# A change to a kernel

A Trainium2 kernel in raw Bass. Each change is traced through the code before it is run; then its result is given, and at the end why.

## The inputs

The reference program's inputs, by name, type and shape:

~~~text
r_bottom_mlp_out: float32 [2048, 128]
ids: int32 [2048, 27]
tbl_0: float32 [1000, 128]
tbl_1: float32 [12500, 128]
tbl_2: float32 [1000, 128]
tbl_3: float32 [1000, 128]
tbl_4: float32 [125000, 128]
tbl_5: float32 [1000, 128]
tbl_6: float32 [1250, 128]
tbl_7: float32 [1250, 128]
tbl_8: float32 [1000, 128]
tbl_9: float32 [1250, 128]
tbl_10: float32 [1000, 128]
tbl_11: float32 [12500, 128]
tbl_12: float32 [1000, 128]
tbl_13: float32 [12500, 128]
tbl_14: float32 [1000, 128]
tbl_15: float32 [1250, 128]
tbl_16: float32 [1250, 128]
tbl_17: float32 [1000, 128]
tbl_18: float32 [1000, 128]
tbl_19: float32 [12500, 128]
tbl_20: float32 [1250, 128]
tbl_21: float32 [1250, 128]
tbl_22: float32 [1250, 128]
tbl_23: float32 [12500, 128]
tbl_24: float32 [1000, 128]
tbl_25: float32 [1250, 128]
tbl_26: float32 [1000, 128]
W_top1: float32 [607, 512]
b_top1: float32 [512]
W_top2: float32 [512, 256]
b_top2: float32 [256]
W_top3: float32 [256, 1]
~~~

## The kernel

This version passes the check below. Parts that the changes do not touch are left out, as marked.

~~~python
import concourse.bass as bass
from concourse import mybir
from contextlib import ExitStack
BATCH, FEATURES, D = 2048, 27, 128
SMALL_VOCAB = 1000
ONEHOT_TABLES = 12
BLOCK, HALF, TILE = 512, 256, 128
BLOCKS, HALVES, TILES = BATCH // BLOCK, BATCH // HALF, BLOCK // TILE
FIRST, LAST, END = 0, BLOCKS - 1, HALVES - 1
PAD = 32
GROUP = 4
J = HALF // GROUP
PG = FEATURES - 1
PAIRS = FEATURES * PG // 2
CHUNK_AT = (0, 120, 231, 351)
CHUNKS = tuple(b - a for a, b in zip(CHUNK_AT, CHUNK_AT[1:]))
CHUNK = max(CHUNKS)
H1, H2 = 512, 256
HIGH, LOW = 0, 1
def is_at(i, h):
    return isinstance(i, int) and i == h
def slots(vocabs):
    onehot = [f for f in range(FEATURES) if vocabs[f] == SMALL_VOCAB][:ONEHOT_TABLES]
    gathered = [f for f in range(FEATURES) if f not in onehot]
    return gathered, onehot
def pair_rows(order):
    rows = []
    for f in range(1, FEATURES):
        for g in range(f):
            a, b = max(order[f], order[g]), min(order[f], order[g])
            rows.append(D + a * (a - 1) // 2 + b)
    return rows
def pair_reads():
    reads = []
    for n in range(PG):
        at = n * (n + 1) // 2
        c = [at < edge for edge in CHUNK_AT[1:]].index(True)
        cuts = (0, 16, n + 1) if n + 1 in (17, 19, 23) else (0, n + 1)
        for a, b in zip(cuts, cuts[1:]):
            reads.append((n, c, at - CHUNK_AT[c] + a, a, b))
    return reads
def dlrm_tower(nc, bottom, ids, ids_onehot, tables, w_bottom_a, w_pairs, w_bottom_b, b1, w2, b2, w3, scratch, out):
    fp32, fp32r, i32 = mybir.dt.float32, mybir.dt.float32r, mybir.dt.int32
    ALU = mybir.AluOpType
    ACT = mybir.ActivationFunctionType
    gathered, onehot = slots([t.shape[0] for t in tables])
    NG, NO = len(gathered), len(onehot)
    VB = 8
    VP = SMALL_VOCAB // VB
    VP_A = VP // 16 * 16
    FQ = 4
    TQ = (NG + FQ - 1) // FQ
    ID_SLOTS = 3
    HOT_SLOTS = 4
    PIECES = 4
    PIECE = BLOCK // PIECES
    PER_SLOT = NO // ID_SLOTS
    assert TQ == 4 and VP <= 128 and NO == 12
    HOTS = NO * VB
    HOTS_INSIDE = HOTS - NO
# ... lines 61 to 68 left out
    BUILDS = len(plan)
    BUILD_BANKS, GRAM_BANKS = 2, 4
    banks = [use[1] % BUILD_BANKS if use[0] == "hot" else
             BUILD_BANKS + use[2] % GRAM_BANKS if use[1] < 3 else (use[2] + NO) % BUILD_BANKS for use in plan]
    def bank_slots(u):
        return range(u * FQ, min((u + 1) * FQ, NG))
    def nth(*use):
        return plan.index(use)
    def used_count(i, a):
        return HOTS_INSIDE * i + a - a // VB + 1
    JT = TILE // GROUP
    DUO = GROUP // 2
    STRIP = DUO * PAD
    GB = JT // 4
    TILE_GRAMS = 2
    GRAMS = TILE_GRAMS * TILES
    GM = STRIP + DUO * FEATURES - 1
    EB = JT // 2
    GR = (GROUP - 1) * PAD + PG
    RB = 4
    RG = (PG + RB - 1) // RB
    M1, M2 = H1 // 128, H2 // 128
    reads = pair_reads()
    READS = len(reads)
    CHUNK_READS = [len([r for r in reads if r[1] == c]) for c in range(3)]
    DENSE = M1 + M2 + 1
    TAIL = RG + 3
    ctx = ExitStack()
    with ctx:
        def sb(name, shape, dt):
            return ctx.enter_context(nc.sbuf_tensor(name, shape, dt))
        def sem(name):
            return ctx.enter_context(nc.semaphore(name))
        def here():
            return (nc.sbuf_base + 31) // 32 * 32
        def over(name, shape, dt, at):
            return nc.alloc_sbuf_tensor_at(name, shape, dt, offset=at)
        WORD = 4
        embT_at = here()
# ... lines 108 to 110 left out
        raw = [over(f"raw{q}", [128, VB * D], fp32, table_at + (2 * q + LOW) * VB * D * WORD) for q in range(NO)]
        hot_at = here()
        hot = sb("hot", [128, HOT_SLOTS, BLOCK], fp32r)
        botT_at = here()
        botT = sb("botT", [128, 2, HALF], fp32r)
        bot = over("bot", [128, HALF], fp32, botT_at + LOW * HALF * WORD)
        pairT_at = here()
        pairT = sb("pairT", [CHUNK, 2, 3, HALF], fp32r)
        pairX = over("pairX", [CHUNK, 3, HALF], fp32, pairT_at + LOW * 3 * HALF * WORD)
        h2 = over("h2", [128, M2, HALF], fp32, pairT_at)
        h1_at = here()
        h1 = sb("h1", [128, M1, HALF], fp32)
        y = over("y", [1, HALF], fp32, h1_at)
        gram_at = here()
        gram = sb("gram", [GM, DUO, PG, JT], fp32)
        gram_end = over("gram_end", [GR, PG, J], fp32, gram_at)
        w1b_more = over("w1b_more", [128, H1], fp32, gram_at)
        w1p_at = here()
        w1p = sb("w1p", [CHUNK, 2, 3, H1], fp32r)
        w1p_raw = over("w1p_raw", [CHUNK, 3, H1], fp32, w1p_at + LOW * 3 * H1 * WORD)
        w1b_at = here()
        w1b = sb("w1b", [128, 2, H1], fp32r)
        w1b_raw = over("w1b_raw", [128, H1], fp32, w1b_at + LOW * H1 * WORD)
        w2s = sb("w2s", [128, M1, H2], fp32)
        w3s = sb("w3s", [128, M2], fp32)
        b1s = sb("b1s", [128, M1], fp32)
# ... lines 137 to 140 left out
        vocab_i = sb("vocab_i", [128, 1], i32)
        vocab = sb("vocab", [128, 1], fp32)
        ident = sb("ident", [128, 128], fp32)
        end_botT = over("end_botT", [128, 2, HALF], fp32r, hot_at)
        end_bot = over("end_bot", [128, HALF], fp32, hot_at + LOW * HALF * WORD)
        KIB = 1024
        packed = over("packed", [J, GROUP, PAIRS], fp32, embT_at)
        end_pairT = over("end_pairT", [CHUNK, 2, 3, HALF], fp32r, embT_at + 6 * KIB)
        end_h1 = over("end_h1", [128, M1, HALF], fp32, embT_at + 12 * KIB)
        end_h2 = over("end_h2", [128, M2, HALF], fp32, embT_at + 16 * KIB)
        end_y = over("end_y", [1, HALF], fp32, embT_at + 18 * KIB)
        ps_build = [ctx.enter_context(nc.psum_tensor(f"ps_build{i}", [128, 512], fp32)) for i in range(BUILD_BANKS)]
        ps_gram = [ctx.enter_context(nc.psum_tensor(f"ps_gram{i}", [128, 1024], fp32)) for i in range(2)]
        ps_dense = [ctx.enter_context(nc.psum_tensor(f"ps_dense{i}", [128, 512], fp32)) for i in range(2)]
        consts_made = sem("consts_made")
        weights_in = sem("weights_in")
# ... lines 157 to 160 left out
        bot_in = sem("bot_in")
        gram_out = sem("gram_out")
        pairs_in = [sem(f"pairs_in{c}") for c in range(3)]
        table_high = sem("table_high")
        table_low = sem("table_low")
        w1b_added = sem("w1b_added")
        weights_high = sem("weights_high")
        weights_low = sem("weights_low")
        loads_begun = sem("loads_begun")
        gathers_begun = sem("gathers_begun")
        gather_sent = sem("gather_sent")
# ... lines 172 to 176 left out
        gram_dve = sem("gram_dve")
        gram_act = sem("gram_act")
        densed = sem("densed")
        bot_high = sem("bot_high")
        bot_low = sem("bot_low")
        pair_high = sem("pair_high")
        pair_low = sem("pair_low")
        h1_made = sem("h1_made")
        dense_act = sem("dense_act")
        end_bot_in = sem("end_bot_in")
        end_bot_high = sem("end_bot_high")
        end_bot_low = sem("end_bot_low")
        end_densed = sem("end_densed")
        end_pair_high = sem("end_pair_high")
        end_pair_low = sem("end_pair_low")
        end_h1_made = sem("end_h1_made")
        end_act = sem("end_act")
        pack_dve = sem("pack_dve")
# ... lines 195 to 198 left out
        WEIGHT_LOADS = 7
        TILE_OUT = 16 * GROUP
        def gram_piece(b):
            src = gram_banks[b][0:GM, 0:GB * DUO * PG].rearrange("p (g c) -> p c g", g=GB)
            return gram.rearrange("p k n j -> p (k n) j")[:, :, b * GB:(b + 1) * GB], src
        def end_piece(t, b):
            src = gram_banks[2 * t + b][0:GR, 0:EB * PG].rearrange("p (g n) -> p n g", n=PG)
            return gram_end[:, :, t * JT + b * EB:t * JT + (b + 1) * EB], src
        gram_banks = [b[:, h * 512:(h + 1) * 512] for b in ps_gram for h in (0, 1)]
        end_ring = gram_banks + ps_build
        def build_at(s):
            return (ps_build + gram_banks)[banks[s]]
        def dense_at(w):
            return ps_dense[w % 2]
        def end_at(w):
            return end_ring[w % len(end_ring)]
        def pack_pieces(u):
            for n in range(u * RB, min((u + 1) * RB, PG)):
                f = n + 1
                at = f * (f - 1) // 2
                src = end_at(u)[0:J, (n % RB) * 128:(n % RB + 1) * 128]
                yield packed[0:J, :, at:at + f], src.rearrange("p (k g) -> p k g", k=GROUP)[:, :, 0:f]
        block = ctx.enter_context(nc.Block())
        @block.sync
        def _(sp):
            def load_idx(s, t0, t1):
                src = ids.rearrange("(t p) f -> p t f", p=TILE)
                sp.dma_start(idx[:, t0:t1, :], src[:, t0:t1, :]).then_inc(idx_in[s], 16)
            def load_ids(n):
                src = ids_onehot[n:n + 1, 0:BLOCK]
                sp.dma_start(id_raw[:, n % ID_SLOTS, :], src.broadcast_to([128, BLOCK])).then_inc(id_in[n % ID_SLOTS], 16)
            def load_id_piece(i, n, p):
                if p == 0:
                    ids_free(i, n)
                src = ids_onehot[n:n + 1, i * BLOCK + p * PIECE:i * BLOCK + (p + 1) * PIECE]
                dst = id_raw[:, n % ID_SLOTS, p * PIECE:(p + 1) * PIECE]
                sp.dma_start(dst, src.broadcast_to([128, PIECE])).then_inc(id_in[n % ID_SLOTS], 16)
            def pace(i, g):
                if g < (TILES - 1) * NG or i < LAST:
                    sp.wait_ge(gather_sent, NG * (TILES * i + 1) + g + 1)
            def load_table(q):
                src = tables[onehot[q]].rearrange("(p v) d -> p (v d)", v=VB)
                sp.dma_start(raw[q][0:VP_A, :], src[0:VP_A, :]).then_inc(raw_in[q], 16)
                sp.dma_start(raw[q][VP_A:VP, :], src[VP_A:VP, :]).then_inc(raw_in[q], 16)
            def ids_free(i, n):
                h, m = (i, n - ID_SLOTS) if n >= ID_SLOTS else (i - 1, [m for m in range(NO) if m % ID_SLOTS == n][-1])
                sp.wait_ge(hot_made, HOTS * h + VB * (m + 1))
                sp.sem_inc(loads_begun, 1)
            def dense_free(h):
                if not is_at(h, 0):
                    sp.wait_ge(densed, DENSE * (h - 1) + M1)
            def load_bottom(h, at):
                dense_free(h)
                sp.sem_inc(loads_begun, 1)
                sp.dma_start(bot[:, :], bottom[:, bass.ds(at, HALF)]).then_inc(bot_in, 16)
            def write_gram(i, t):
                sp.wait_ge(gram_dve, GRAMS * i + TILE_GRAMS * (t + 1))
                sp.wait_ge(gram_act, GRAMS * i + TILE_GRAMS * (t + 1))
                sp.sem_inc(loads_begun, 1)
                for k in range(GROUP):
                    row = k // DUO * STRIP + k % DUO * FEATURES
                    src = gram[row:row + PG, k % DUO, :, :].rearrange("p n j -> p (n j)")
                    sp.dma_start(scratch[t * GROUP + k, :, :, :].rearrange("r n j -> r (n j)"), src).then_inc(gram_out, 16)
            def pairs_written(i, half):
                sp.wait_ge(gram_out, TILE_OUT * (TILES * i + 2 * half + 2))
                sp.sem_inc(loads_begun, 1)
            def read_pairs(half, s):
                src = scratch[half * 2 * GROUP:(half + 1) * 2 * GROUP, :, :, :].rearrange("g r n j -> r g n j")
                n, c, p, a, b = reads[s]
                sp.dma_start(pairX[p:p + b - a, c, :].rearrange("p (g j) -> p g j", j=JT),
                             src[a:b, :, n, :]).then_inc(pairs_in[c], 16)
            def store(h, at, src=y):
                sp.wait_ge(dense_act, (M2 + 1) * (h + 1))
                sp.sem_inc(loads_begun, 1)
                sp.dma_start(out[bass.ds(at, HALF), :].rearrange("b o -> o b"), src[:, :]).then_inc(out_done, 16)
            def one_block(i, at, more=True):
                a, b = 2 * i - 2, 2 * i - 1
                later = [(n, p) for n in range(ID_SLOTS, NO) for p in range(PIECES)]
                load_bottom(a, at - BLOCK)
                pairs_written(i - 1, 0)
                for s in range(READS):
                    pace(i, 7 * s // 8)
                    read_pairs(0, s)
                    load_id_piece(i, *later[s])
                for n, p in later[READS:]:
                    load_id_piece(i, n, p)
                load_bottom(b, at - HALF)
                pairs_written(i - 1, 1)
                for s in range(READS):
                    pace(i, 34 + 4 * s // 7)
                    read_pairs(1, s)
                store(a, at - BLOCK)
                for t in range(TILES if more else 2):
                    write_gram(i, t)
                    if more and t < ID_SLOTS:
                        for p in range(PIECES):
                            load_id_piece(i + 1, t, p)
# ... lines 296 to 331 left out
        def _(pool):
            nc.gpsimd.iota(vocab_i[:, :], pattern=[[1, 1]], base=0, channel_multiplier=VB).then_inc(consts_made, 1)
            nc.gpsimd.memset(ident[:, :], 0.0).then_inc(consts_made, 1)
            pool.wait_ge(consts_made, 2)
            nc.gpsimd.affine_select(out=ident[:, :], in_=ident[:, :], compare_op=ALU.not_equal, fill=1.0, base=0,
                                    pattern=[[-1, 128]], channel_multiplier=1).then_inc(consts_made, 1)
            def gather(i, t):
                for u in range(TQ):
                    h, before = (i, t - 2) if t >= 2 else (i - 1, t + 2)
                    if h >= 0:
                        pool.wait_ge(built, BUILDS * h + nth("rows", before, u) + 1)
                    pool.sem_inc(gathers_begun, 1)
                    for s in bank_slots(u):
                        f = gathered[s]
                        nc.gpsimd.indirect_dma_start(
                            rows[:, t % 2, s * D:(s + 1) * D], None, tables[f],
                            bass.IndirectOffsetOnAxis(idx[:, TILES * i + t, f:f + 1], 0)).then_inc(rows_in[t % 2][u], 16)
                        pool.sem_inc(gather_sent, 1)
            pool.wait_ge(idx_in[0], 16)
            gather(0, 0)
            pool.wait_ge(idx_in[1], 16)
            for t in range(1, TILES):
                gather(0, t)
            for i in range(1, BLOCKS):
                for t in range(TILES):
                    gather(i, t)
        @block.vector
        def _(dve):
            def low_part(dst, whole, high):
                return nc.vector.tensor_tensor(dst, whole, high.bitcast(fp32), ALU.subtract)
            def split_table(q):
                dve.wait_ge(table_high, q + 1)
                low_part(table[0:VP, q, LOW, :], raw[q][0:VP, :], table[0:VP, q, HIGH, :]).then_inc(table_low, 1)
            def make_hot(i, a):
                n, v = a // VB, a % VB
                s = n % ID_SLOTS
                shifted = id_raw[0:VP, s, :].bitcast(fp32)
                if v == 0:
                    use = n // ID_SLOTS + 1
                    dve.wait_ge(id_in[s], 16 * (use if i == FIRST else PER_SLOT + PIECES * (PER_SLOT * (i - 1) + use)))
                    nc.vector.tensor_scalar(shifted, id_raw[0:VP, s, :], vocab[0:VP, 0:1], None,
                                            ALU.subtract).then_inc(id_shifted, 1)
                    dve.wait_ge(id_shifted, NO * i + n + 1)
                if a >= HOT_SLOTS or not is_at(i, FIRST):
                    h, used = (i, a - HOT_SLOTS) if a >= HOT_SLOTS else (i - 1, a - HOT_SLOTS + HOTS)
                    if used % VB == VB - 1:
                        dve.wait_ge(built, BUILDS * h + nth("hot", used // VB) + 1)
                    else:
                        dve.wait_ge(hot_used, used_count(h, used))
                nc.vector.tensor_scalar(hot[0:VP, a % HOT_SLOTS, :], shifted, float(v), None,
                                        ALU.is_equal).then_inc(hot_made, 1)
            def empty_gram(i, t):
                if not (is_at(i, FIRST) and t == 0):
                    dve.wait_ge(gram_out, TILE_OUT * (TILES * i + t))
                for n in range(2):
                    dve.wait_ge(grammed[0], GRAMS * i + TILE_GRAMS * t + n + 1)
                    nc.vector.tensor_copy(*gram_piece(2 * n + 0)).then_inc(gram_dve, 1)
            def empty_end(t):
                if t == 0:
                    dve.wait_ge(gram_out, TILE_OUT * (TILES * LAST + 2))
                dve.wait_ge(grammed[0], GRAMS * LAST + 2 * TILE_GRAMS + t + 1)
                nc.vector.tensor_copy(*end_piece(t, 0)).then_inc(gram_dve, 1)
            def bottom_low(h):
                dve.wait_ge(bot_high, h + 1)
                low_part(botT[:, LOW, :], bot[:, :], botT[:, HIGH, :]).then_inc(bot_low, 1)
            def pairs_low(h):
                for c in range(3):
                    n = CHUNKS[c]
                    dve.wait_ge(pair_high, 3 * h + c + 1)
                    low_part(pairT[0:n, LOW, c, :], pairX[0:n, c, :], pairT[0:n, HIGH, c, :]).then_inc(pair_low, 1)
            def split_weights():
                dve.wait_ge(weights_in, 16 * WEIGHT_LOADS)
                nc.vector.tensor_tensor(w1b_raw[:, :], w1b_raw[:, :], w1b_more[:, :], ALU.add).then_inc(w1b_added, 1)
                dve.wait_ge(weights_high, 1)
                low_part(w1p[:, LOW, :, :], w1p_raw[:, :, :], w1p[:, HIGH, :, :]).then_inc(weights_low, 1)
                dve.wait_ge(weights_high, 2)
                low_part(w1b[:, LOW, :], w1b_raw[:, :], w1b[:, HIGH, :]).then_inc(weights_low, 1)
            def grams(i):
                empty_gram(i, 0)
                if i > FIRST:
                    bottom_low(2 * i - 1)
                    pairs_low(2 * i - 1)
                empty_gram(i, 1)
                make_hot(i + 1, 0)
                make_hot(i + 1, 1)
                empty_gram(i, 2)
                make_hot(i + 1, 2)
                make_hot(i + 1, 3)
                empty_gram(i, 3)
            def hots(i):
                for a in range(HOT_SLOTS, HOTS):
                    make_hot(i, a)
                    if a == VB * 9 - 1:
                        bottom_low(2 * i - 2)
                        pairs_low(2 * i - 2)
            dve.wait_ge(consts_made, 1)
            nc.vector.tensor_copy(vocab[:, :], vocab_i[:, :]).then_inc(dve_step, 1)
            dve.wait_ge(dve_step, 1)
            split_table(0)
            for n in range(NO):
                for v in range(VB):
                    make_hot(FIRST, n * VB + v)
                    if v == 3 and n + 1 < NO:
                        split_table(n + 1)
            split_weights()
            grams(FIRST)
            for i in range(1, LAST):
                hots(i)
                grams(i)
            hots(LAST)
            empty_gram(LAST, 0)
            bottom_low(2 * LAST - 1)
            pairs_low(2 * LAST - 1)
            empty_gram(LAST, 1)
            empty_end(0)
            dve.wait_ge(end_bot_high, 1)
            low_part(end_botT[:, LOW, :], end_bot[:, :], end_botT[:, HIGH, :]).then_inc(end_bot_low, 1)
            empty_end(1)
            for u in range(0, RG, 2):
                dve.wait_ge(end_densed, u + 1)
                for dst, src in pack_pieces(u):
                    last = nc.vector.tensor_copy(dst, src)
                last.then_inc(pack_dve, 1)
            for c in range(3):
                n = CHUNKS[c]
                dve.wait_ge(end_pair_high, c + 1)
                low_part(end_pairT[0:n, LOW, c, :], end_at(RG + c)[0:n, 0:HALF],
                         end_pairT[0:n, HIGH, c, :]).then_inc(end_pair_low, 1)
            bottom_low(END - 1)
            pairs_low(END - 1)
        @block.scalar
        def _(act):
            def load_weights():
                for dst, src in ((w1b_raw[:, :], w_bottom_a), (w1b_more[:, :], w_bottom_b),
                                 (w1p_raw[:, :, :], w_pairs.rearrange("(c p) h -> p c h", c=3)),
                                 (w2s[:, :, :], w2.rearrange("(c p) h -> p c h", p=128)),
                                 (w3s[:, :], w3), (b1s[:, :], b1), (b2s[:, :], b2)):
                    act.dma_start(dst, src).then_inc(weights_in, 16)
            def split_table(q):
                act.wait_ge(raw_in[q], 32)
                nc.scalar.copy(table[0:VP, q, HIGH, :], raw[q][0:VP, :]).then_inc(table_high, 1)
            def split_weights():
                act.wait_ge(weights_in, 16 * WEIGHT_LOADS)
                nc.scalar.copy(w1p[:, HIGH, :, :], w1p_raw[:, :, :]).then_inc(weights_high, 1)
                act.wait_ge(w1b_added, 1)
                nc.scalar.copy(w1b[:, HIGH, :], w1b_raw[:, :]).then_inc(weights_high, 1)
            def emb_hot(i, n):
                s = nth("hot", n)
                act.wait_ge(built, BUILDS * i + s + 1)
                nc.scalar.copy(embT[:, :, NG + n], build_at(s)[:, :]).then_inc(emb_done, 1)
            def emb_rows(i, t, u):
                s = nth("rows", t, u)
                n = len(bank_slots(u))
                act.wait_ge(built, BUILDS * i + s + 1)
                src = build_at(s)[:, 0:n * 128].rearrange("p (f b) -> p b f", f=n)
                nc.scalar.copy(embT[:, t * TILE:(t + 1) * TILE, u * FQ:u * FQ + n], src).then_inc(emb_done, 1)
            def empty_gram(i, t):
                if not (is_at(i, FIRST) and t == 0):
                    act.wait_ge(gram_out, TILE_OUT * (TILES * i + t))
                for n in range(2):
                    act.wait_ge(grammed[1], GRAMS * i + TILE_GRAMS * t + n + 1)
                    nc.scalar.copy(*gram_piece(2 * n + 1)).then_inc(gram_act, 1)
            def empty_end(t):
                if t == 0:
                    act.wait_ge(gram_out, TILE_OUT * (TILES * LAST + 2))
                act.wait_ge(grammed[1], GRAMS * LAST + 2 * TILE_GRAMS + t + 1)
                nc.scalar.copy(*end_piece(t, 1)).then_inc(gram_act, 1)
            def bottom_high(h):
                act.wait_ge(bot_in, 16 * (h + 1))
                nc.scalar.copy(botT[:, HIGH, :], bot[:, :]).then_inc(bot_high, 1)
            def pairs_high(h):
                for c in range(3):
                    n = CHUNKS[c]
                    act.wait_ge(pairs_in[c], 16 * CHUNK_READS[c] * (h + 1))
                    nc.scalar.copy(pairT[0:n, HIGH, c, :], pairX[0:n, c, :]).then_inc(pair_high, 1)
            def layer1(h, m):
                if m == 0 and not is_at(h, 0):
                    act.wait_ge(out_done, 16 * h)
                act.wait_ge(densed, DENSE * h + m + 1)
                nc.scalar.activation(h1[:, m, :], dense_at(m)[:, 0:HALF], ACT.Relu,
                                     bias=b1s[:, m:m + 1]).then_inc(h1_made, 1)
            def layer2(h, m):
                act.wait_ge(densed, DENSE * h + M1 + m + 1)
                nc.scalar.activation(h2[:, m, :], dense_at(M1 + m)[:, 0:HALF], ACT.Relu,
                                     bias=b2s[:, m:m + 1]).then_inc(dense_act, 1)
            def layer3(h):
                act.wait_ge(densed, DENSE * h + DENSE)
                bank = dense_at(M1 + M2)[0:1, 0:HALF]
                nc.scalar.copy(y[:, :].rearrange("p (t j k) -> p t k j", t=2, k=GROUP),
                               bank.rearrange("p (t k j) -> p t k j", t=2, k=GROUP)).then_inc(dense_act, 1)
            def one_block(i, dense):
                for use in order:
                    if use[0] == "hot":
                        emb_hot(i, use[1])
                        if is_at(i, FIRST):
                            if use[1] + 2 < NO:
                                split_table(use[1] + 2)
                            if use[1] == NO - 4:
                                load_weights()
                            if use[1] == NO - 1:
                                split_weights()
                    elif use[0] == "rows":
                        emb_rows(i, use[1], use[2])
                        if dense and use[1:] in ((1, 1), (3, 2)):
                            h = 2 * i - 2 + use[1] // 2
                            bottom_high(h)
                            pairs_high(h)
                    elif use[0] == "gram":
                        if is_at(i, LAST) and use[1] >= 2:
                            empty_end(use[1] - 2)
                        else:
                            empty_gram(i, use[1])
                    elif dense:
                        h = 2 * i - 2 + use[1]
                        if use[0] == "one":
                            layer1(h, 2 * use[2])
                            layer1(h, 2 * use[2] + 1)
                        elif use[0] == "two":
                            for m in range(M2):
                                layer2(h, m)
                        else:
                            layer3(h)
                    if is_at(i, LAST) and use == ("one", 1, 1):
                        act.wait_ge(end_bot_in, 16)
                        nc.scalar.copy(end_botT[:, HIGH, :], end_bot[:, :]).then_inc(end_bot_high, 1)
            split_table(0)
            split_table(1)
            one_block(FIRST, False)
# ... lines 560 to 562 left out
            for u in range(1, RG, 2):
                act.wait_ge(end_densed, u + 1)
                for dst, src in pack_pieces(u):
                    last = nc.scalar.copy(dst, src)
                last.then_inc(pack_act, 1)
            for c in range(3):
                n = CHUNKS[c]
                act.wait_ge(end_densed, RG + c + 1)
                nc.scalar.copy(end_pairT[0:n, HIGH, c, :], end_at(RG + c)[0:n, 0:HALF]).then_inc(end_pair_high, 1)
            bottom_high(END - 1)
            pairs_high(END - 1)
            for m in range(M1):
                act.wait_ge(end_densed, TAIL + m + 1)
                nc.scalar.activation(end_h1[:, m, :], end_at(TAIL + m)[:, 0:HALF], ACT.Relu,
                                     bias=b1s[:, m:m + 1]).then_inc(end_h1_made, 1)
            for m in range(M1):
                layer1(END - 1, m)
            for m in range(M2):
                act.wait_ge(end_densed, TAIL + M1 + m + 1)
                nc.scalar.activation(end_h2[:, m, :], end_at(TAIL + M1 + m)[:, 0:HALF], ACT.Relu,
                                     bias=b2s[:, m:m + 1]).then_inc(end_act, 1)
# ... lines 584 to 590 left out
        def _(pe):
            def build_bank(i, s):
                same = [n for n in range(BUILDS) if banks[n] == banks[s]]
                if s > same[0]:
                    pe.wait_ge(emb_done, BUILDS * i + same[same.index(s) - 1] + 1)
                elif not is_at(i, FIRST):
                    pe.wait_ge(emb_done, BUILDS * (i - 1) + same[-1] + 1)
                    if banks[s] >= BUILD_BANKS:
                        pe.wait_ge(gram_dve, GRAMS * i)
                        pe.wait_ge(gram_act, GRAMS * i)
                return build_at(s)
            def dense_bank(h, w):
                if w < 2:
                    if not is_at(h, 0):
                        pe.wait_ge(dense_act, (M2 + 1) * h - w)
                elif w < 2 + M1:
                    pe.wait_ge(h1_made, M1 * h + w - 1)
                else:
                    pe.wait_ge(dense_act, (M2 + 1) * h + 1)
                return dense_at(w)
            def end_bank(w):
                freed = w - len(end_ring)
                if 0 <= freed < RG:
                    pe.wait_ge(pack_act if freed % 2 else pack_dve, freed // 2 + 1)
                elif RG <= freed < TAIL:
                    pe.wait_ge(end_pair_low, freed - RG + 1)
                elif freed >= TAIL:
                    pe.wait_ge(end_h1_made, freed - TAIL + 1)
                return end_at(w)
            def onehot_unit(i, n):
                bank = build_bank(i, nth("hot", n))
                if is_at(i, FIRST):
                    pe.wait_ge(table_low, n + 1)
                for v in range(VB):
                    a = n * VB + v
                    pe.wait_ge(hot_made, HOTS * i + a + 1)
                    for bits in (HIGH, LOW):
                        last = nc.tensor.matmul(bank[:, :], table[0:VP, n, bits, v * D:(v + 1) * D],
                                                hot[0:VP, a % HOT_SLOTS, :],
                                                start=(v == bits == 0), stop=(v == VB - 1 and bits == LOW))
                    last.then_inc(built if v == VB - 1 else hot_used, 1)
            def transpose_rows(i, t, u):
                bank = build_bank(i, nth("rows", t, u))
                pe.wait_ge(rows_in[t % 2][u], 16 * len(bank_slots(u)) * (2 * i + t // 2 + 1))
                for f, s in enumerate(bank_slots(u)):
                    last = nc.tensor.transpose(bank[:, f * 128:(f + 1) * 128], rows[:, t % 2, s * D:(s + 1) * D], ident[:, :])
                last.then_inc(built, 1)
            def built_before(i, t):
                pe.wait_ge(emb_done, BUILDS * i + (BUILDS if t == 3 else BUILDS - TQ))
# ... lines 640 to 653 left out
            def end_products(t):
                built_before(LAST, t + 2)
                if t == 0:
                    pe.wait_ge(gram_dve, GRAMS * LAST + 2 * TILE_GRAMS)
                    pe.wait_ge(gram_act, GRAMS * LAST + 2 * TILE_GRAMS)
                for b in range(2):
                    for g in range(EB):
                        for k in range(GROUP):
                            x = embT[:, (t + 2) * TILE + (b * EB + g) * GROUP + k, :]
                            last = nc.tensor.matmul(gram_banks[2 * t + b][PAD * k:PAD * k + PG, g * PG:(g + 1) * PG],
                                                    x[:, 0:PG], x[:, 1:FEATURES], start=True, stop=True,
                                                    tile_position=(0, PAD * k))
                    last.then_inc(grammed[b], 1)
            def split_product(bank, w, x, first=False, end=False):
                for m, (a, b) in enumerate(((HIGH, HIGH), (HIGH, LOW), (LOW, HIGH))):
                    last = nc.tensor.matmul(bank, w(a), x(b), start=(first and m == 0), stop=(end and m == 2))
                return last
            def bottom_step(bank, x, m):
                split_product(bank, lambda a: w1b[:, a, m * 128:(m + 1) * 128], lambda b: x[:, b, :], first=True)
            def pairs_step(bank, x, m, c):
                n = CHUNKS[c]
                return split_product(bank, lambda a: w1p[0:n, a, c, m * 128:(m + 1) * 128], lambda b: x[0:n, b, c, :],
                                     end=(c == 2))
            def layer1(h, m):
                bank = dense_bank(h, m)[:, 0:HALF]
                if m == 0:
                    pe.wait_ge(bot_low, h + 1)
                if m == 0 and is_at(h, 0):
                    pe.wait_ge(weights_low, 2)
                bottom_step(bank, botT, m)
                for c in range(3):
                    if m == 0:
                        pe.wait_ge(pair_low, 3 * h + c + 1)
                    last = pairs_step(bank, pairT, m, c)
                last.then_inc(densed, 1)
            def layer2(h, m):
                bank = dense_bank(h, M1 + m)
                for c in range(M1):
                    if m == 0:
                        pe.wait_ge(h1_made, M1 * h + c + 1)
                    last = nc.tensor.matmul(bank[:, 0:HALF], w2s[:, c, m * 128:(m + 1) * 128], h1[:, c, :],
                                            start=(c == 0), stop=(c == M1 - 1))
                last.then_inc(densed, 1)
            def layer3(h):
                bank = dense_bank(h, M1 + M2)
                for c in range(M2):
                    pe.wait_ge(dense_act, (M2 + 1) * h + c + 1)
                    last = nc.tensor.matmul(bank[0:1, 0:HALF], w3s[:, c:c + 1], h2[:, c, :],
                                            start=(c == 0), stop=(c == M2 - 1))
                last.then_inc(densed, 1)
            def relayout():
                pe.wait_ge(gram_dve, GRAMS * LAST + 2 * TILE_GRAMS + 2)
                pe.wait_ge(gram_act, GRAMS * LAST + 2 * TILE_GRAMS + 2)
                for u in range(RG):
                    bank = end_bank(u)
                    for n in range(u * RB, min((u + 1) * RB, PG)):
                        last = nc.tensor.transpose(bank[0:J, (n % RB) * 128:(n % RB) * 128 + GR], gram_end[0:GR, n, :],
                                                   ident[0:GR, 0:GR])
                    last.then_inc(end_densed, 1)
            def pairs_back():
                pe.wait_ge(pack_dve, (RG + 1) // 2)
                pe.wait_ge(pack_act, RG // 2)
                for c in range(3):
                    bank = end_bank(RG + c)
                    for k in range(GROUP):
                        last = nc.tensor.transpose(bank[0:CHUNKS[c], k * J:(k + 1) * J],
                                                   packed[0:J, k, CHUNK_AT[c]:CHUNK_AT[c + 1]], ident[0:J, 0:J])
                    last.then_inc(end_densed, 1)
            def end_layer1():
                pe.wait_ge(end_bot_low, 1)
                for m in range(M1):
                    bottom_step(end_bank(TAIL + m)[:, 0:HALF], end_botT, m)
                for m in range(M1):
                    for c in range(3):
                        if m == 0:
                            pe.wait_ge(end_pair_low, c + 1)
                        last = pairs_step(end_at(TAIL + m)[:, 0:HALF], end_pairT, m, c)
                    last.then_inc(end_densed, 1)
            def end_layer2():
                for m in range(M2):
                    bank = end_bank(TAIL + M1 + m)
                    for c in range(M1):
                        if m == 0:
                            pe.wait_ge(end_h1_made, c + 1)
                        last = nc.tensor.matmul(bank[:, 0:HALF], w2s[:, c, m * 128:(m + 1) * 128], end_h1[:, c, :],
                                                start=(c == 0), stop=(c == M1 - 1))
                    last.then_inc(end_densed, 1)
            def end_layer3():
                bank = end_bank(TAIL + M1 + M2)
                for c in range(M2):
                    pe.wait_ge(end_act, c + 1)
                    last = nc.tensor.matmul(bank[0:1, 0:HALF], w3s[:, c:c + 1], end_h2[:, c, :],
                                            start=(c == 0), stop=(c == M2 - 1))
                last.then_inc(end_densed, 1)
            def one_block(i, dense):
                for use in order:
                    if use[0] == "hot":
                        onehot_unit(i, use[1])
                    elif use[0] == "rows":
                        transpose_rows(i, use[1], use[2])
                    elif use[0] == "gram":
                        if is_at(i, LAST) and use[1] >= 2:
                            end_products(use[1] - 2)
                        else:
                            pair_products(i, use[1])
                    elif dense:
                        h = 2 * i - 2 + use[1]
                        if use[0] == "one":
                            layer1(h, 2 * use[2])
                            layer1(h, 2 * use[2] + 1)
                        elif use[0] == "two":
                            for m in range(M2):
                                layer2(h, m)
                        else:
                            layer3(h)
# ... lines 769 to 787 left out
def kernel(**inputs):
# ... lines 789 to 800 left out
    w_pairs = _np.zeros((3, CHUNK, H1), w1.dtype)
# ... lines 802 to 816 left out
    def operand(name, a):
        a = _np.ascontiguousarray(a)
        arrays[name + "_dram"] = a
        return nc.dram_tensor(name + "_dram", a.shape, _mybir.dt.from_np(a.dtype), kind="ExternalInput").ap()
# ... lines 821 to 823 left out
    args["scratch"] = nc.dram_tensor("gram_dram", (TILES * GROUP, PG, PG, TILE // GROUP), _mybir.dt.float32, kind="Internal").ap()
    args["out"] = nc.dram_tensor("y_dram", (BATCH, 1), _mybir.dt.float32, kind="ExternalOutput").ap()
# ... lines 826 to 829 left out
~~~

## The check

Each version is built for the chip and then run in the instruction-level simulator with its race detector on. The run must end, and the outputs must be finite and agree with the reference within bounds. A version can fail by a data race, a semaphore race, a deadlock, NaN or inf, wrong values, a read of memory that it has not written, or a refusal by the build. The simulator fills memory that was never written with NaN and refuses most reads of bytes that still belong to an earlier tile. The race detector takes semaphore waits and drains, with what follows from them, as order. Queue order serves between TensorE's matmuls and transposes, except in the row-tile case below; on another engine it does not order a compute instruction's write after an earlier compute instruction's read, whatever the distance. It also counts as data races, when nothing orders them, two engines on one PSUM bank and 32-partition quadrant, reads included; two matmuls from different row tiles of one tiling mode into one bank and quadrant; and two Pool instructions in which different Q7 cores both read or both write the same 16 partitions, the cores being counted from each operand's start partition. A wait on an engine's compute instruction covers its earlier compute instructions. Most reads of SBUF or PSUM bytes last written under another tensor's name are refused, padding included.

## Change 1, to the kernel above

~~~diff
--- before.py
+++ after.py
@@ -111,13 +111,9 @@
         raw = [over(f"raw{q}", [128, VB * D], fp32, table_at + (2 * q + LOW) * VB * D * WORD) for q in range(NO)]
         hot_at = here()
         hot = sb("hot", [128, HOT_SLOTS, BLOCK], fp32r)
-        botT_at = here()
-        botT = sb("botT", [128, 2, HALF], fp32r)
-        bot = over("bot", [128, HALF], fp32, botT_at + LOW * HALF * WORD)
-        pairT_at = here()
-        pairT = sb("pairT", [CHUNK, 2, 3, HALF], fp32r)
-        pairX = over("pairX", [CHUNK, 3, HALF], fp32, pairT_at + LOW * 3 * HALF * WORD)
-        h2 = over("h2", [128, M2, HALF], fp32, pairT_at)
+        bot = sb("bot", [128, HALF], fp32)
+        pairT = sb("pairT", [CHUNK, 3, HALF], fp32)
+        h2 = sb("h2", [128, M2, HALF], fp32)
         h1_at = here()
         h1 = sb("h1", [128, M1, HALF], fp32)
         y = over("y", [1, HALF], fp32, h1_at)
@@ -125,12 +121,8 @@
         gram = sb("gram", [GM, DUO, PG, JT], fp32)
         gram_end = over("gram_end", [GR, PG, J], fp32, gram_at)
         w1b_more = over("w1b_more", [128, H1], fp32, gram_at)
-        w1p_at = here()
-        w1p = sb("w1p", [CHUNK, 2, 3, H1], fp32r)
-        w1p_raw = over("w1p_raw", [CHUNK, 3, H1], fp32, w1p_at + LOW * 3 * H1 * WORD)
-        w1b_at = here()
-        w1b = sb("w1b", [128, 2, H1], fp32r)
-        w1b_raw = over("w1b_raw", [128, H1], fp32, w1b_at + LOW * H1 * WORD)
+        w1p = sb("w1p", [CHUNK, 3, H1], fp32)
+        w1b = sb("w1b", [128, H1], fp32)
         w2s = sb("w2s", [128, M1, H2], fp32)
         w3s = sb("w3s", [128, M2], fp32)
         b1s = sb("b1s", [128, M1], fp32)
@@ -141,11 +133,10 @@
         vocab_i = sb("vocab_i", [128, 1], i32)
         vocab = sb("vocab", [128, 1], fp32)
         ident = sb("ident", [128, 128], fp32)
-        end_botT = over("end_botT", [128, 2, HALF], fp32r, hot_at)
-        end_bot = over("end_bot", [128, HALF], fp32, hot_at + LOW * HALF * WORD)
+        end_bot = over("end_bot", [128, HALF], fp32, hot_at)
         KIB = 1024
         packed = over("packed", [J, GROUP, PAIRS], fp32, embT_at)
-        end_pairT = over("end_pairT", [CHUNK, 2, 3, HALF], fp32r, embT_at + 6 * KIB)
+        end_pairT = over("end_pairT", [CHUNK, 3, HALF], fp32, embT_at + 6 * KIB)
         end_h1 = over("end_h1", [128, M1, HALF], fp32, embT_at + 12 * KIB)
         end_h2 = over("end_h2", [128, M2, HALF], fp32, embT_at + 16 * KIB)
         end_y = over("end_y", [1, HALF], fp32, embT_at + 18 * KIB)
@@ -164,8 +155,6 @@
         table_high = sem("table_high")
         table_low = sem("table_low")
         w1b_added = sem("w1b_added")
-        weights_high = sem("weights_high")
-        weights_low = sem("weights_low")
         loads_begun = sem("loads_begun")
         gathers_begun = sem("gathers_begun")
         gather_sent = sem("gather_sent")
@@ -177,18 +166,12 @@
         gram_dve = sem("gram_dve")
         gram_act = sem("gram_act")
         densed = sem("densed")
-        bot_high = sem("bot_high")
-        bot_low = sem("bot_low")
-        pair_high = sem("pair_high")
-        pair_low = sem("pair_low")
         h1_made = sem("h1_made")
         dense_act = sem("dense_act")
         end_bot_in = sem("end_bot_in")
-        end_bot_high = sem("end_bot_high")
-        end_bot_low = sem("end_bot_low")
         end_densed = sem("end_densed")
-        end_pair_high = sem("end_pair_high")
-        end_pair_low = sem("end_pair_low")
+        end_pair_act = sem("end_pair_act")
+        end_pair_dve = sem("end_pair_dve")
         end_h1_made = sem("end_h1_made")
         end_act = sem("end_act")
         pack_dve = sem("pack_dve")
@@ -265,7 +248,7 @@
             def read_pairs(half, s):
                 src = scratch[half * 2 * GROUP:(half + 1) * 2 * GROUP, :, :, :].rearrange("g r n j -> r g n j")
                 n, c, p, a, b = reads[s]
-                sp.dma_start(pairX[p:p + b - a, c, :].rearrange("p (g j) -> p g j", j=JT),
+                sp.dma_start(pairT[p:p + b - a, c, :].rearrange("p (g j) -> p g j", j=JT),
                              src[a:b, :, n, :]).then_inc(pairs_in[c], 16)
             def store(h, at, src=y):
                 sp.wait_ge(dense_act, (M2 + 1) * (h + 1))
@@ -391,26 +374,12 @@
                     dve.wait_ge(gram_out, TILE_OUT * (TILES * LAST + 2))
                 dve.wait_ge(grammed[0], GRAMS * LAST + 2 * TILE_GRAMS + t + 1)
                 nc.vector.tensor_copy(*end_piece(t, 0)).then_inc(gram_dve, 1)
-            def bottom_low(h):
-                dve.wait_ge(bot_high, h + 1)
-                low_part(botT[:, LOW, :], bot[:, :], botT[:, HIGH, :]).then_inc(bot_low, 1)
-            def pairs_low(h):
-                for c in range(3):
-                    n = CHUNKS[c]
-                    dve.wait_ge(pair_high, 3 * h + c + 1)
-                    low_part(pairT[0:n, LOW, c, :], pairX[0:n, c, :], pairT[0:n, HIGH, c, :]).then_inc(pair_low, 1)
-            def split_weights():
+            def add_weights():
                 dve.wait_ge(weights_in, 16 * WEIGHT_LOADS)
-                nc.vector.tensor_tensor(w1b_raw[:, :], w1b_raw[:, :], w1b_more[:, :], ALU.add).then_inc(w1b_added, 1)
-                dve.wait_ge(weights_high, 1)
-                low_part(w1p[:, LOW, :, :], w1p_raw[:, :, :], w1p[:, HIGH, :, :]).then_inc(weights_low, 1)
-                dve.wait_ge(weights_high, 2)
-                low_part(w1b[:, LOW, :], w1b_raw[:, :], w1b[:, HIGH, :]).then_inc(weights_low, 1)
+                nc.vector.tensor_tensor(w1b[:, :], w1b[:, :], w1b_more[:, :], ALU.add).then_inc(w1b_added, 1)
+                dve.wait_ge(w1b_added, 1)
             def grams(i):
                 empty_gram(i, 0)
-                if i > FIRST:
-                    bottom_low(2 * i - 1)
-                    pairs_low(2 * i - 1)
                 empty_gram(i, 1)
                 make_hot(i + 1, 0)
                 make_hot(i + 1, 1)
@@ -421,9 +390,6 @@
             def hots(i):
                 for a in range(HOT_SLOTS, HOTS):
                     make_hot(i, a)
-                    if a == VB * 9 - 1:
-                        bottom_low(2 * i - 2)
-                        pairs_low(2 * i - 2)
             dve.wait_ge(consts_made, 1)
             nc.vector.tensor_copy(vocab[:, :], vocab_i[:, :]).then_inc(dve_step, 1)
             dve.wait_ge(dve_step, 1)
@@ -433,48 +399,35 @@
                     make_hot(FIRST, n * VB + v)
                     if v == 3 and n + 1 < NO:
                         split_table(n + 1)
-            split_weights()
+            add_weights()
             grams(FIRST)
             for i in range(1, LAST):
                 hots(i)
                 grams(i)
             hots(LAST)
             empty_gram(LAST, 0)
-            bottom_low(2 * LAST - 1)
-            pairs_low(2 * LAST - 1)
             empty_gram(LAST, 1)
             empty_end(0)
-            dve.wait_ge(end_bot_high, 1)
-            low_part(end_botT[:, LOW, :], end_bot[:, :], end_botT[:, HIGH, :]).then_inc(end_bot_low, 1)
             empty_end(1)
             for u in range(0, RG, 2):
                 dve.wait_ge(end_densed, u + 1)
                 for dst, src in pack_pieces(u):
                     last = nc.vector.tensor_copy(dst, src)
                 last.then_inc(pack_dve, 1)
-            for c in range(3):
-                n = CHUNKS[c]
-                dve.wait_ge(end_pair_high, c + 1)
-                low_part(end_pairT[0:n, LOW, c, :], end_at(RG + c)[0:n, 0:HALF],
-                         end_pairT[0:n, HIGH, c, :]).then_inc(end_pair_low, 1)
-            bottom_low(END - 1)
-            pairs_low(END - 1)
+            n = CHUNKS[1]
+            dve.wait_ge(end_densed, RG + 2)
+            nc.vector.tensor_copy(end_pairT[0:n, 1, :], end_at(RG + 1)[0:n, 0:HALF]).then_inc(end_pair_dve, 1)
         @block.scalar
         def _(act):
             def load_weights():
-                for dst, src in ((w1b_raw[:, :], w_bottom_a), (w1b_more[:, :], w_bottom_b),
-                                 (w1p_raw[:, :, :], w_pairs.rearrange("(c p) h -> p c h", c=3)),
+                for dst, src in ((w1b[:, :], w_bottom_a), (w1b_more[:, :], w_bottom_b),
+                                 (w1p[:, :, :], w_pairs.rearrange("(c p) h -> p c h", c=3)),
                                  (w2s[:, :, :], w2.rearrange("(c p) h -> p c h", p=128)),
                                  (w3s[:, :], w3), (b1s[:, :], b1), (b2s[:, :], b2)):
                     act.dma_start(dst, src).then_inc(weights_in, 16)
             def split_table(q):
                 act.wait_ge(raw_in[q], 32)
                 nc.scalar.copy(table[0:VP, q, HIGH, :], raw[q][0:VP, :]).then_inc(table_high, 1)
-            def split_weights():
-                act.wait_ge(weights_in, 16 * WEIGHT_LOADS)
-                nc.scalar.copy(w1p[:, HIGH, :, :], w1p_raw[:, :, :]).then_inc(weights_high, 1)
-                act.wait_ge(w1b_added, 1)
-                nc.scalar.copy(w1b[:, HIGH, :], w1b_raw[:, :]).then_inc(weights_high, 1)
             def emb_hot(i, n):
                 s = nth("hot", n)
                 act.wait_ge(built, BUILDS * i + s + 1)
@@ -496,14 +449,6 @@
                     act.wait_ge(gram_out, TILE_OUT * (TILES * LAST + 2))
                 act.wait_ge(grammed[1], GRAMS * LAST + 2 * TILE_GRAMS + t + 1)
                 nc.scalar.copy(*end_piece(t, 1)).then_inc(gram_act, 1)
-            def bottom_high(h):
-                act.wait_ge(bot_in, 16 * (h + 1))
-                nc.scalar.copy(botT[:, HIGH, :], bot[:, :]).then_inc(bot_high, 1)
-            def pairs_high(h):
-                for c in range(3):
-                    n = CHUNKS[c]
-                    act.wait_ge(pairs_in[c], 16 * CHUNK_READS[c] * (h + 1))
-                    nc.scalar.copy(pairT[0:n, HIGH, c, :], pairX[0:n, c, :]).then_inc(pair_high, 1)
             def layer1(h, m):
                 if m == 0 and not is_at(h, 0):
                     act.wait_ge(out_done, 16 * h)
@@ -529,13 +474,9 @@
                             if use[1] == NO - 4:
                                 load_weights()
                             if use[1] == NO - 1:
-                                split_weights()
+                                act.wait_ge(w1b_added, 1)
                     elif use[0] == "rows":
                         emb_rows(i, use[1], use[2])
-                        if dense and use[1:] in ((1, 1), (3, 2)):
-                            h = 2 * i - 2 + use[1] // 2
-                            bottom_high(h)
-                            pairs_high(h)
                     elif use[0] == "gram":
                         if is_at(i, LAST) and use[1] >= 2:
                             empty_end(use[1] - 2)
@@ -551,9 +492,6 @@
                                 layer2(h, m)
                         else:
                             layer3(h)
-                    if is_at(i, LAST) and use == ("one", 1, 1):
-                        act.wait_ge(end_bot_in, 16)
-                        nc.scalar.copy(end_botT[:, HIGH, :], end_bot[:, :]).then_inc(end_bot_high, 1)
             split_table(0)
             split_table(1)
             one_block(FIRST, False)
@@ -565,12 +503,10 @@
                 for dst, src in pack_pieces(u):
                     last = nc.scalar.copy(dst, src)
                 last.then_inc(pack_act, 1)
-            for c in range(3):
+            for c in (0, 2):
                 n = CHUNKS[c]
                 act.wait_ge(end_densed, RG + c + 1)
-                nc.scalar.copy(end_pairT[0:n, HIGH, c, :], end_at(RG + c)[0:n, 0:HALF]).then_inc(end_pair_high, 1)
-            bottom_high(END - 1)
-            pairs_high(END - 1)
+                nc.scalar.copy(end_pairT[0:n, c, :], end_at(RG + c)[0:n, 0:HALF]).then_inc(end_pair_act, 1)
             for m in range(M1):
                 act.wait_ge(end_densed, TAIL + m + 1)
                 nc.scalar.activation(end_h1[:, m, :], end_at(TAIL + m)[:, 0:HALF], ACT.Relu,
@@ -608,12 +544,14 @@
                 else:
                     pe.wait_ge(dense_act, (M2 + 1) * h + 1)
                 return dense_at(w)
+            def end_pairs_out(c):
+                pe.wait_ge(end_pair_dve if c == 1 else end_pair_act, c // 2 + 1)
             def end_bank(w):
                 freed = w - len(end_ring)
                 if 0 <= freed < RG:
                     pe.wait_ge(pack_act if freed % 2 else pack_dve, freed // 2 + 1)
                 elif RG <= freed < TAIL:
-                    pe.wait_ge(end_pair_low, freed - RG + 1)
+                    end_pairs_out(freed - RG)
                 elif freed >= TAIL:
                     pe.wait_ge(end_h1_made, freed - TAIL + 1)
                 return end_at(w)
@@ -664,26 +602,22 @@
                                                     x[:, 0:PG], x[:, 1:FEATURES], start=True, stop=True,
                                                     tile_position=(0, PAD * k))
                     last.then_inc(grammed[b], 1)
-            def split_product(bank, w, x, first=False, end=False):
-                for m, (a, b) in enumerate(((HIGH, HIGH), (HIGH, LOW), (LOW, HIGH))):
-                    last = nc.tensor.matmul(bank, w(a), x(b), start=(first and m == 0), stop=(end and m == 2))
-                return last
             def bottom_step(bank, x, m):
-                split_product(bank, lambda a: w1b[:, a, m * 128:(m + 1) * 128], lambda b: x[:, b, :], first=True)
+                nc.tensor.matmul(bank, w1b[:, m * 128:(m + 1) * 128], x[:, :], start=True, stop=False)
             def pairs_step(bank, x, m, c):
                 n = CHUNKS[c]
-                return split_product(bank, lambda a: w1p[0:n, a, c, m * 128:(m + 1) * 128], lambda b: x[0:n, b, c, :],
-                                     end=(c == 2))
+                return nc.tensor.matmul(bank, w1p[0:n, c, m * 128:(m + 1) * 128], x[0:n, c, :],
+                                        start=False, stop=(c == 2))
             def layer1(h, m):
                 bank = dense_bank(h, m)[:, 0:HALF]
                 if m == 0:
-                    pe.wait_ge(bot_low, h + 1)
+                    pe.wait_ge(bot_in, 16 * (h + 1))
                 if m == 0 and is_at(h, 0):
-                    pe.wait_ge(weights_low, 2)
-                bottom_step(bank, botT, m)
+                    pe.wait_ge(w1b_added, 1)
+                bottom_step(bank, bot, m)
                 for c in range(3):
                     if m == 0:
-                        pe.wait_ge(pair_low, 3 * h + c + 1)
+                        pe.wait_ge(pairs_in[c], 16 * CHUNK_READS[c] * (h + 1))
                     last = pairs_step(bank, pairT, m, c)
                 last.then_inc(densed, 1)
             def layer2(h, m):
@@ -720,13 +654,13 @@
                                                    packed[0:J, k, CHUNK_AT[c]:CHUNK_AT[c + 1]], ident[0:J, 0:J])
                     last.then_inc(end_densed, 1)
             def end_layer1():
-                pe.wait_ge(end_bot_low, 1)
+                pe.wait_ge(end_bot_in, 16)
                 for m in range(M1):
-                    bottom_step(end_bank(TAIL + m)[:, 0:HALF], end_botT, m)
+                    bottom_step(end_bank(TAIL + m)[:, 0:HALF], end_bot, m)
                 for m in range(M1):
                     for c in range(3):
                         if m == 0:
-                            pe.wait_ge(end_pair_low, c + 1)
+                            end_pairs_out(c)
                         last = pairs_step(end_at(TAIL + m)[:, 0:HALF], end_pairT, m, c)
                     last.then_inc(end_densed, 1)
             def end_layer2():
~~~

### Trace

1. Inventory, in diff order.
 - Buffers: `bot`, `pairT`, `h2`, `w1p` and `w1b` become plain fp32 tensors with no HIGH/LOW half. `end_bot` moves to `hot_at`, and `end_pairT` becomes [CHUNK, 3, HALF].
 - Semaphores: the bottom, pair and weight high/low ones go. `end_pair_act` and `end_pair_dve` arrive.
 - SP: `read_pairs` writes `pairT`.
 - DVE: `bottom_low`, `pairs_low` and the low splits go. `add_weights` and a copy of end chunk 1 arrive.
 - ACT: `split_weights`, `bottom_high`, `pairs_high` and the `end_botT` copy go. End chunks 0 and 2 stay.
 - PE: `end_pairs_out` is new, there is one fp32 matmul per step, and the waits are now on `bot_in`, `w1b_added`, `pairs_in` and `end_bot_in`.

2. Space and overlays. Per partition, `botT` goes 2 to 1 KiB, `pairT` 6 to 3 plus `h2` 2, `w1p` 12 to 6 and `w1b` 4 to 2, so the total falls. `packed` takes 4*351*4 = 5616 bytes, below 6 KiB. `end_pairT` takes 6 to 9 KiB, and `end_h1` starts at 12. No new overlap appears.

3. Does `end_bot` now cover bytes its load did not wait for? It was at `hot_at`+1024..2047 and is now at 0..1023. A hot slot is 512*4 = 2048 bytes, so both ranges lie in slot 0, which every hot write and matmul covers whole. The SP load's wait is left out, but a wait that freed the old half frees the new one. PE reads under the name `end_bot`, which the DMA writes.

4. Weights. ACT issues seven loads, 112 increments in all. DVE waits `16 * WEIGHT_LOADS` = 112, adds `w1b_more` into `w1b`, increments `w1b_added`, and waits for it. PE waits `w1b_added` at h = 0, m = 0, so `w1p`, `w2s` and `w3s` are ordered through DVE's wait. ACT waits for the same semaphore at hot 11 before its first dense activation, so `b1s` and `b2s` follow too. `w1b_more` shares bytes with `gram`: DVE's own wait and ACT's wait both follow the add's read, so the first gram copies are ordered. Is there a cycle? `add_weights` comes after hot 95, which needs PE's one-hot unit 11, and ACT blocks only after emptying unit 11's bank. The loads were issued at hot 8. No cycle.

5. `bot` and `pairT` in the main loop, with DENSE = 4+2+1 = 7.
 - h = 0: PE waits `bot_in` 16 and `pairs_in[c]` 16*CHUNK_READS[c].
 - h = 1: SP first waits `densed` >= 4, so all four layer-1 units of h = 0 have read both buffers.
 - h = 5: it waits 7*4+4 = 32.
 Loads of h+1 start only after PE passed its counts for h, so no later increment can fill an earlier count. DMAs finish out of order, and each wait is for the full number. Rows 0:n are all written: the pieces split at 16 still cover n+1 rows, and 8 groups of 32 give 256 columns.

6. `h2`. ACT's `layer2(h, m)` waits `densed` at 7h+5+m. That is after PE's layer 3 of h-1, which is the previous reader. PE's layer 3 waits `dense_act`. Having its own bytes removes the old sharing with pairs.

7. Did a removed DVE or ACT step carry order for DRAM `scratch`? `read_pairs(1, s)` reads groups 8..15 for b = 2i-1, and `write_gram(i, 2)` rewrites groups 8..11. Before, `pairs_low(2 * i - 1)` stood ahead of `empty_gram(i, 1)`, so `gram_dve` at 8i+6 implied that the reads had ended. SP itself waits only `store(a)` and the two gram counts. `store(a)` covers half 0 only: layer 3 of a comes after PE's wait for a's pairs, which protects `write_gram(i, 0)` and `write_gram(i, 1)`.

8. What order is left for half 1? `gram_dve` at 8i+6 implies `grammed[0]` for tile 2, a PE matmul. If `("one", 1, 0)` stands before `("gram", 2)` in `order`, PE has already waited `pairs_in[c]` for b, and the chain reads, PE, DVE, SP closes. `order` is in lines left out. The printed code gives hints:
 - The old DVE sequence required the unit after gram 0, or PE would have waited for ever.
 - The old DVE split b between tiles 0 and 1, ready for immediate use.
 - At LAST the old DVE waited for ACT's copy after `("one", 1, 1)` between `empty_end(0)` and `empty_end(1)`, which fits that unit lying before gram 3 and `("one", 1, 0)` earlier still.
 An interleaving of gram 0, gram 1 and one(1,0) before gram 2 fits all three. This is likely but not proven by printed lines. For LAST, no tile 2 or 3 is written to scratch.

9. PE legality. `w1b[:, m*128:...]` is fp32 [128,128] and `bot` is fp32 [128,256]. Chunk operands are 120, 111 and 120 rows on both sides. Outputs are 256 fp32 columns, half a bank. `start=True` is only on the bottom step and `stop` at c = 2, so each bank has one open group. Layer 2 already multiplies fp32 by fp32, and plain fp32 is not coarser than the three-term split.

10. End banks, with RG = 7, TAIL = 10 and a ring of 6. `pairs_back` uses w = 7, 8, 9, which are ring banks 1, 2, 3. ACT reads banks 1 and 3 while DVE reads bank 2, so no bank is shared. DVE waits `end_densed` >= 9, which is chunk 1 finished. ACT waits 8 and 10.
 - w = 10, 11, 12 free packs 4, 5, 6: `pack_dve` 3, `pack_act` 3, `pack_dve` 4.
 - w = 13 frees chunk 0: `end_pair_act` >= 1.
 - w = 14 frees chunk 1: `end_pair_dve` >= 1 (1//2+1).
 - w = 15 frees chunk 2: `end_pair_act` >= 2.
 - w = 16 frees unit 10: `end_h1_made` >= 1.
 In `end_layer1` the waits at m = 0 are act 1, dve 1, act 2, each matching its writer. ACT and DVE need only `pairs_back`, which PE issues before, so there is no cycle.

11. Other removed waits. Dense banks are still guarded by `dense_act` 3h-w and `h1_made` 4h+w-1. Slots of `hot`, `embT` and `gram` use `built`, `hot_used`, `emb_done` and `gram_out`, all untouched. The last half that uses `bot` and `pairT`, h = 6, is read by PE after `bot_in` 112. Its loads are in lines left out but keep the same names `bot` and `pairT`. No printed use of a deleted name remains.

12. Weighing. No fault is certain. The riskiest new direct access is PE's read of the DMA-written `pairT`, closed by `pe.wait_ge(pairs_in[c], 16 * CHUNK_READS[c] * (h + 1))` going in and by `dense_free` going out. The remaining risk is a DRAM race on `scratch` groups 8..15, should `order` place `("one", 1, 0)` after gram 2. The hints point the other way, so the forecast is a pass.

Verdict before the run: it passes the check (chance of passing: 82 in 100).

### Result

The version passed the check. It also gave the right result on a Trainium2 chip.

## Why change 1 passed

A near version failed with a data race:

~~~text
RaceCondition: Single-core race (core 0)
WRITE(gram) without proper synchronization with prior op READ(w1b_more_63) which is DVE instruction #122, but this WRITE is only synchronized with DVE instructions through #121.
Prior Instruction I-2217 : DVE TensorTensor wait:S[weights_in]>=112 out=[dt.float32@w1b_set:[[512, 128], [1, 512]]] in=[dt.float32@w1b_set:[[512, 128], [1, 512]], dt.float32@w1b_more_63_set:[[512, 128], [1, 512]]] op=AluOpType.add  update:S[w1b_added]++1
Current Instruction I-3081 : ACT TensorCopy wait:S[grammed1]>=1 out=[dt.float32@gram_set+8:[[1664, 117], [32, 52], [1, 8]]] in=[dt.float32@ps_gram0_set+512:[[1024, 117], [1, 52], [52, 8]]]  update:S[gram_act]++1
~~~

From that version to this one:

~~~diff
--- before.py
+++ after.py
@@ -474,4 +474,6 @@
                             if use[1] == NO - 4:
                                 load_weights()
+                            if use[1] == NO - 1:
+                                act.wait_ge(w1b_added, 1)
                     elif use[0] == "rows":
                         emb_rows(i, use[1], use[2])
~~~

The easiest place to break was the memory that `w1b_more` shares with `gram`, both at `gram_at`. DVE reads `w1b_more` in the `ALU.add` of `add_weights`, and ACT later writes `gram` in `empty_gram`. In the kernel before the change ACT was ordered after that add by `act.wait_ge(w1b_added, 1)` inside `split_weights`, which it ran at hot unit `NO - 1`. The change removes `split_weights`, since no high copy of the weights is made, and puts the bare `act.wait_ge(w1b_added, 1)` at the same place in `one_block`.

The near version lacks exactly those two lines. Its message names the pair: DVE I-2217, the add that reads `w1b_more_63`, and ACT I-3081, a copy into `gram` that waits only `S[grammed1]>=1`. That ACT write was synchronized with DVE only through #121, while the add is #122. `grammed` comes from PE, whose waits up to there reach DVE's hot and table work but not the add.

The rule comes from the message and the check: a semaphore chain must reach the earlier read before another engine overwrites its bytes. DVE's own gram copies follow its wait on `w1b_added`. The same ACT wait also orders its first use of `b1s` after the weight loads, through DVE's wait on `weights_in`.

The trace in hindsight. The forecast was right. Step 4 decided it: it names the sharing of `w1b_more` with `gram` and closes it with ACT's own wait as well as DVE's, which is what the near version's race confirms. One detail is false: step 7 says that SP waits only for `store(a)` and the two gram counts, but between the gram writes `load_id_piece(i + 1, t, p)` also waits on `hot_made` in `ids_free`. That wait does not order the reads of `scratch`, so the conclusion stands. Recounted: 7 loads give 112; `packed` takes 5616 bytes; `dense_free` waits 4 and, at h = 5, 32; `end_bank` frees units 4 to 10 for w = 10 to 16. Steps 7 and 8 rested on the left-out `order`, and step 3 partly on a left-out load of `end_bot`. The pass settles both doubts for the checker, and the chip run gave the right result. Step 12 ranked `pairT` as riskiest, whereas the near version broke at the overlay of step 4.

To carry over. When a change removes a block of engine work, list the waits inside it and check whether any also ordered that engine's later writes over bytes shared with another tensor, as ACT's wait on `w1b_added` did for `gram`.
